# Graph network block: edge counts, head-softmax attention, convolution, gated relational layers

A Trainium2 kernel in Tile, and a series of changes to it. Each change is traced through the code, then its result is given.

The kernel counts edges between 512 nodes by multiplying one-hot and sign rows of 128-edge chunks on TensorE, 132 chunks spread over four destination ranges whose chunk spans overlap, and accumulates each range in a pair of PSUM banks. While counting runs, it projects q, k and v and starts the first four of eight attention blocks, whose softmax runs over the eight heads; `basis_step` interleaves matmuls that combine relation weights into DRAM. After `edges.close()` the same PSUM and SBUF space serves the feed-forward, convolution, normalised-graph and two gated relational layers. Tiles come from pools whose tags share a fixed number of slots, and semaphores follow from the tracked reads and writes. `tc.keep_in_program_order` additionally pins chosen instructions to the order in which the code prints them.

## The inputs

The reference program's inputs, by name, type and shape:

~~~text
x: float32 [512, 512]
src: int32 [16896]
dst: int32 [16896]
edge_type_2: int32 [16896]
L0_gnn_Wq: float32 [512, 512]
L0_gnn_bq: float32 [512]
L0_gnn_Wk: float32 [512, 512]
L0_gnn_bk: float32 [512]
L0_gnn_Wv: float32 [512, 512]
L0_gnn_bv: float32 [512]
L0_gnn_Wo: float32 [512, 512]
L0_gnn_bo: float32 [512]
L0_gnn_W1: float32 [512, 1024]
L0_gnn_b1: float32 [1024]
L0_gnn_W2: float32 [1024, 512]
L0_gnn_b2: float32 [512]
L0_gnn_g1: float32 [512]
L0_gnn_be1: float32 [512]
L0_gnn_g2: float32 [512]
L0_gnn_be2: float32 [512]
L1_gnn_lin_W: float32 [512, 512]
L1_gnn_lin_b: float32 [512]
L1_gnn_lin_a: float32 [512]
L1_gnn_conv_W1: float32 [2, 512, 512]
L1_gnn_conv_b1: float32 [2, 512]
L1_gnn_conv_a: float32 [2]
L1_gnn_conv_W2: float32 [2, 512, 512]
L1_gnn_conv_b2: float32 [2, 512]
L1_gnn_bn_gamma: float32 [2, 512]
L1_gnn_bn_beta: float32 [2, 512]
L2_gnn_W: float32 [512, 512]
L2_gnn_b: float32 [512]
L3_gnn_basis1: float32 [30, 512, 512]
L3_gnn_att1: float32 [2, 30]
L3_gnn_gate_w1: float32 [2, 512, 1]
L3_gnn_root1: float32 [512, 512]
L3_gnn_bias1: float32 [512]
L3_gnn_basis2: float32 [30, 512, 512]
L3_gnn_att2: float32 [2, 30]
L3_gnn_gate_w2: float32 [2, 512, 1]
L3_gnn_root2: float32 [512, 512]
L3_gnn_bias2: float32 [512]
~~~

## The kernel

This version passes the check below.

~~~python
from contextlib import ExitStack
import concourse.bass as bass
import concourse.tile as tile
from concourse import mybir
from concourse.masks import make_identity
from concourse._compat import with_exitstack
F32 = mybir.dt.float32
F16 = mybir.dt.float16
BF16 = mybir.dt.bfloat16
I32 = mybir.dt.int32
F32R = mybir.dt.float32r
AF = mybir.ActivationFunctionType
ALU = mybir.AluOpType
AX = mybir.AxisListType
P = 128
N = 512
D = 512
T = N // P
E = 16896
NCH = E // P
H = 8
HD = D // H
NB = 30
KB = NB * T
RB = 4
G = 16
FEW = 4095
LESS = 2.0 ** -12
MARGIN = 2
SIGNED = (14, 24, 24, 24)
BEHIND = 6
AHEAD = 4
EPS = 1e-5
SLOPE = 0.01
FAR = -1e30
HALF = 1984 * LESS
ROUND = 1.5 * 2.0 ** 23
BQ, BK, B1, CB1, CB2, GAM, BET, GW1, GW2, NCOL = 0, 4, 8, 16, 24, 32, 40, 48, 56, 64
CA, AT1, AT2, NSC = 0, 2, 62, 122
ROWS = ["bv", "bo", "g1", "be1", "b2", "g2", "be2", "lin_b", "lin_a", "l2_b", "bias1", "bias2"]
class Stream:
    def __init__(self, loads, ahead):
        self.loads, self.tiles, self.at, self.ahead = loads, [], 0, ahead
        self.start(ahead)
    def start(self, upto):
        while len(self.tiles) < min(upto, len(self.loads)):
            self.tiles.append(self.loads[len(self.tiles)]())
    def take(self):
        self.at += 1
        self.start(self.at + self.ahead - 1)
        return self.tiles[self.at - 1]
@with_exitstack
def gnn_kernel(ctx: ExitStack, tc: tile.TileContext, out: bass.AP, a: dict):
    nc = tc.nc
    const = ctx.enter_context(tc.tile_pool(name="const", bufs=1))
    small = ctx.enter_context(tc.tile_pool(name="small", bufs=2))
    work = ctx.enter_context(tc.tile_pool(name="work", bufs=1))
    wpool = ctx.enter_context(tc.tile_pool(name="w", bufs=3))
    rpool = ctx.enter_context(tc.tile_pool(name="rows", bufs=5))
    spool = ctx.enter_context(tc.tile_pool(name="sums", bufs=2))
    bpool = ctx.enter_context(tc.tile_pool(name="basis", bufs=AHEAD))
    pbas = ctx.enter_context(tc.tile_pool(name="pbas", bufs=1, space=bass.MemoryType.PSUM))
    edges = ExitStack()
    psum = [edges.enter_context(tc.tile_pool(name="psum", bufs=1, space=bass.MemoryType.PSUM))]
    turn = [["ao", "ao", "ps"], 0]
    def bank(tag):
        return psum[-1].tile([P, 512], F32, tag=tag, name=tag, bufs={"cnt": 2, "ao": 2, "ps": 1, "acc": 4, "pr": 2, "pg": 1}[tag])
    def ps():
        turn[1] += 1
        return bank(turn[0][turn[1] % len(turn[0])])
    def big(tag):
        return work.tile([P, T, 512], F32, tag=tag, name="big" + tag)
    def nat(ap):
        return ap.rearrange("(k p) f -> p k f", p=P)
    ep = edges.enter_context(tc.tile_pool(name="edges", bufs=1))
    op = edges.enter_context(tc.tile_pool(name="onehot", bufs=BEHIND + 1))
    raw = ExitStack()
    rp = raw.enter_context(tc.tile_pool(name="raw", bufs=1))
    idx = rp.tile([P, 3, P], I32, name="idx")
    idx2 = rp.tile([NCH - P, 3, P], I32, name="idx2")
    for i, name in enumerate(("dst", "src", "edge_type_2")):
        nc.sync.dma_start(idx[:, i, :], a[name][0:P * P].rearrange("(c p) -> c p", p=P))
        nc.sync.dma_start(idx2[:, i, :], a[name][P * P:E].rearrange("(c p) -> c p", p=P))
    x = const.tile([P, T, D], F32, name="x")
    for t in range(T):
        nc.scalar.dma_start(x[:, t, :], a["x"][t * P:(t + 1) * P, :])
    ident = const.tile([P, P], F32, name="ident")
    make_identity(nc, ident)
    share = NCH // T
    span = [(max(0, share * t - MARGIN), min(NCH, share * t + share + MARGIN)) for t in range(T)]
    tiles_of = [[t for t in range(T) if span[t][0] <= c < span[t][1]] for c in range(NCH)]
    lim = rp.tile([P, 2, NCH], F32, name="lim")
    for c0 in range(NCH):
        if c0 and tiles_of[c0] == tiles_of[c0 - 1]:
            continue
        c1 = next((c for c in range(c0, NCH) if tiles_of[c] != tiles_of[c0]), NCH)
        nc.gpsimd.memset(lim[:, 0, c0:c1], float(P * tiles_of[c0][0]))
        nc.gpsimd.memset(lim[:, 1, c0:c1], float(P * tiles_of[c0][-1] + P))
    cols = const.tile([P, NCOL], F32, name="cols")
    nc.gpsimd.dma_start(cols, a["cols"])
    scal = const.tile([P, NSC], F32, name="scal")
    nc.gpsimd.dma_start(scal, a["scal"].to_broadcast([P, NSC]))
    it = rp.tile([P, N], I32, name="it")
    nc.gpsimd.iota(it, pattern=[[1, N]], base=0, channel_multiplier=0)
    Bc = [const.tile([P, T, N], F32, name=f"Bc{r}") for r in range(2)]
    zero = ep.tile([P, 512], F16, name="zero")
    nc.gpsimd.memset(zero, 0.0)
    apart = const.tile([P, T, N], BF16, name="apart")
    nc.gpsimd.memset(apart, 1.0)
    def w_load(ap, queue=nc.gpsimd):
        def load():
            t = wpool.tile([P, T, 512], F32, tag="w", name="w")
            queue.dma_start(t, nat(ap))
            return t
        return load
    weights = Stream(
        [w_load(a[n], nc.sync) for n in ("Wq", "Wk", "Wv")] + [w_load(a["Wo"])]
        + [w_load(a["W1"][:, 512 * i:512 * i + 512]) for i in range(2)]
        + [w_load(a["W2"][512 * i:512 * i + 512, :]) for i in range(2)]
        + [w_load(a["lin_WT"])]
        + [w_load(a[n][l]) for l in range(2) for n in ("conv_W1T", "conv_W2T")]
        + [w_load(a[n]) for n in ("l2_W", "root1", "root2")],
        2,
    )
    def row_load(i):
        def load():
            t = rpool.tile([P, 512], F32, tag="row", name="row")
            nc.gpsimd.dma_start(t, a["rows"][i:i + 1, :].to_broadcast([P, 512]))
            return t
        return load
    rows = Stream([row_load(i) for i in range(len(ROWS))], 4)
    def basis_load(l, n, g):
        def load():
            t = bpool.tile([KB, RB, 512], F32, tag="basis", name="basis")
            of = a[f"basis{l + 1}"].rearrange("b (q n j g) o -> (b q) n j g o", q=T, j=4, g=RB)
            nc.sync.dma_start(t, of[:, n, :, g, :])
            return t
        return load
    bases = Stream([basis_load(l, n, g) for l in range(2) for n in range(P // G) for g in range(RB)], 0)
    bases.ahead = AHEAD
    dram = ctx.enter_context(tc.tile_pool(name="dram", bufs=1, space=bass.MemoryType.DRAM))
    summed = [dram.tile([P // G, P, 512], F32, name=f"summed{l}") for l in range(2)]
    wide = [const.tile([P, 64], F32, name=f"wide{l}") for l in range(2)]
    sums = []
    def basis_step(n=1):
        for _ in range(n):
            if bases.at == 2 * P // RB:
                return
            l, at = divmod(bases.at, P // RB)
            t = bases.take()
            n, g = divmod(at, RB)
            if g == 0:
                sums[:] = [pbas.tile([P, 512], F32, tag="bas", name="bas")]
            for j in range(4):
                tc.keep_in_program_order(nc.tensor.matmul(
                    sums[0][32 * j:32 * j + 32, :], lhsT=wide[l][:KB, 24 - 8 * g:56 - 8 * g],
                    rhs=t[:, j, :], start=(g == 0), stop=(g == RB - 1)))
            if g == RB - 1:
                o = spool.tile([P, 512], F32, tag="sums", name="sums")
                nc.scalar.copy(o, sums[0])
                nc.scalar.dma_start(summed[l][n], o)
    def wrel_load(l, r):
        def load():
            t = late.tile([P, T, 512], F32, tag="wrel", name="wrel", bufs=2)
            of = summed[l].rearrange("n (x m) o -> (n x) m o", m=2 * T)
            nc.gpsimd.dma_start(t, of[:, T * r:T * r + T, :])
            return t
        return load
    eps = const.tile([P, 1], F32, name="eps")
    nc.vector.memset(eps, EPS)
    ones = const.tile([P, 1], F32, name="ones")
    nc.vector.memset(ones, 1.0)
    def select():
        vi = rp.tile([P, NB], I32, name="vi")
        nc.gpsimd.iota(vi, pattern=[[-T, NB]], base=0, channel_multiplier=1)
        qi = rp.tile([P, T], I32, name="qi")
        nc.gpsimd.iota(qi, pattern=[[1, T]], base=0, channel_multiplier=0)
        v = rp.tile([P, NB], F32, name="v")
        nc.vector.tensor_copy(v, vi)
        q4 = rp.tile([P, T], F32, name="q4")
        nc.vector.tensor_copy(q4, qi)
        low = rp.tile([P, NB], F32, name="low")
        nc.vector.tensor_scalar(low, v, 0.0, None, op0=ALU.is_ge)
        sel = rp.tile([P, NB], F32, name="sel")
        nc.vector.scalar_tensor_tensor(sel, v, float(T - 1), low, op0=ALU.is_le, op1=ALU.mult)
        pick = rp.tile([P, 5, NB], F32, name="pick")
        nc.vector.tensor_mul(pick[:, 0, :], v, sel)
        att = scal[:, AT1:AT1 + 4 * NB].rearrange("p (x b) -> p x b", b=NB)
        nc.vector.tensor_mul(pick[:, 1:5, :], att, sel[:, None, :].to_broadcast([P, 4, NB]))
        got = rp.tile([P, 5], F32, name="got")
        nc.vector.tensor_reduce(got, pick, AX.X, ALU.add)
        isq = rp.tile([P, T], F32, name="isq")
        nc.vector.tensor_scalar(isq, q4, got[:, 0:1], None, op0=ALU.is_equal)
        for l in range(2):
            nc.gpsimd.memset(wide[l], 0.0)
            for r in range(2):
                at = 1 + 2 * l + r
                nc.vector.tensor_scalar(wide[l][:, 24 + T * r:24 + T * r + T], isq, got[:, at:at + 1], None,
                                        op0=ALU.mult)
    def product(p, pairs):
        for i, (lhsT, rhs) in enumerate(pairs):
            nc.tensor.matmul(p, lhsT=lhsT, rhs=rhs, start=(i == 0), stop=(i == len(pairs) - 1))
    def ts(i):
        return slice(i * P, (i + 1) * P)
    def on(ins):
        return tc.keep_in_program_order(ins)
    def flip(src, s, dst=None):
        p = ps()
        for k in range(T):
            nc.tensor.transpose(p[:, ts(k)], src[:, s, ts(k)], ident)
        p = p.rearrange("q (k n) -> q k n", k=T)
        if dst is None:
            return p
        nc.scalar.copy(dst[:, :, ts(s)], p)
    def stat(name, n=1):
        return small.tile([P, n], F32, name=name, bufs=3)
    def stats(v):
        st = stat("st", 6)
        nc.vector.bn_stats(st, v)
        mv = stat("mv", 2)
        nc.vector.bn_aggr(mv, st)
        sd = stat("sd")
        nc.scalar.activation(sd, mv[:, 1:2], AF.Sqrt, bias=eps)
        rstd = stat("rstd")
        nc.vector.reciprocal(rstd, sd)
        return mv[:, 0:1], rstd
    def norm_relu(to, v):
        mean, rstd = stats(v)
        nm = stat("nm")
        nc.vector.tensor_scalar(nm, mean, rstd, -1.0, op0=ALU.mult, op1=ALU.mult)
        nc.scalar.activation(to, v, AF.Relu, bias=nm, scale=rstd)
    def norm_affine(v, g, b):
        mean, rstd = stats(v)
        nc.vector.scalar_tensor_tensor(v, v, mean, g, op0=ALU.subtract, op1=ALU.mult)
        nc.vector.scalar_tensor_tensor(v, v, rstd, b, op0=ALU.mult, op1=ALU.add)
    far_off = const.tile([P, P], BF16, name="far_off")
    nc.vector.tensor_scalar(far_off, ident, FAR, None, op0=ALU.mult)
    deg = const.tile([P, T], F32, name="deg")
    iot = ep.tile([P, N], F16, name="iot")
    nc.vector.tensor_copy(iot, it)
    key = ep.tile([P, 4, NCH], F32, name="key")
    p = ps()
    pk = p[:, :3 * NCH].rearrange("p (i c) -> p i c", i=3)
    for ix, c0 in ((idx, 0), (idx2, P)):
        n = ix.shape[0]
        kn = rp.tile([n, 3, P], F32, name=f"kn{c0}")
        nc.vector.tensor_copy(kn, ix)
        for i in range(3):
            nc.tensor.transpose(pk[:, i, c0:c0 + n], kn[:, i, :], ident[:n, :n])
    nc.vector.tensor_copy(key[:, 0:2, :], pk[:, 0:2, :])
    nc.vector.tensor_scalar(key[:, 2, :], pk[:, 2, :], 0.0, LESS, op0=ALU.is_equal, op1=ALU.max)
    nc.vector.tensor_scalar(key[:, 3, :], key[:, 1, :], -1.0, 0.5, op0=ALU.mult, op1=ALU.add)
    stray = ep.tile([P, NCH], F32, name="stray")
    flag = const.tile([1, 1], I32, name="flag")
    few = const.tile([1, 1], I32, name="few")
    def look_for_strays():
        over = rp.tile([P, NCH], F32, name="over")
        nc.vector.tensor_tensor(stray, key[:, 0, :], lim[:, 0, :], ALU.is_lt)
        nc.vector.tensor_tensor(over, key[:, 0, :], lim[:, 1, :], ALU.is_ge)
        nc.vector.tensor_add(stray, stray, over)
        some = rp.tile([P, 1], F32, name="some")
        nc.vector.tensor_reduce(some, stray, AX.X, ALU.max)
        p = ps()
        nc.tensor.matmul(p[0:1, 0:1], lhsT=some, rhs=ones, start=True, stop=True)
        nc.vector.tensor_copy(flag, p[0:1, 0:1])
    strayed = dram.tile([2, P, T * N], F32, name="strayed")
    def count_strays():
        far = ep.tile([P, 3, NCH], F32, name="far")
        for r in range(2):
            nc.vector.scalar_tensor_tensor(far[:, r, :], key[:, 0, :], 1.0, stray, op0=ALU.add, op1=ALU.mult)
            kind = small.tile([P, N], F32, name="u")
            nc.vector.tensor_scalar(kind[:, :NCH], key[:, 2, :], 1.0, None, op0=(ALU.is_equal, ALU.not_equal)[r])
            nc.vector.tensor_mul(far[:, r, :], far[:, r, :], kind[:, :NCH])
            nc.vector.memset(Bc[r], 0.0)
        nc.vector.tensor_scalar(far[:, 2, :], key[:, 1, :], 1.0, None, op0=ALU.add)
        nc.vector.tensor_scalar(far, far, -1.0, None, op0=ALU.add)
        with tc.For_i(0, NCH, 1):
            hs = op.tile([P, N], F16, name="hs")
            nc.vector.tensor_scalar(hs, iot, far[:, 2, 0:1], None, op0=ALU.is_equal)
            for t in range(T):
                for r in range(2):
                    hd = op.tile([P, 2 * P], F16, name="hd")
                    nc.vector.tensor_scalar(hd[:, :P], iot[:, ts(t)], far[:, r, 0:1], None, op0=ALU.is_equal)
                    p = bank("ps")
                    nc.tensor.matmul(p, lhsT=hd[:, :P], rhs=hs, start=True, stop=True)
                    nc.vector.tensor_add(Bc[r][:, t, :], Bc[r][:, t, :], p)
            step = small.tile([P, N], F32, name="u")[:, :3 * (NCH - 1)].rearrange("p (i c) -> p i c", i=3)
            nc.vector.tensor_copy(step, far[:, :, 1:])
            nc.vector.tensor_copy(far[:, :, :NCH - 1], step)
        for t in range(T):
            some = small.tile([P, N], F32, name="u")
            nc.vector.tensor_add(some, Bc[0][:, t, :], Bc[1][:, t, :])
            nc.vector.tensor_scalar(apart[:, t, :], some, 0.0, None, op0=ALU.is_equal)
        for r in range(2):
            nc.gpsimd.dma_start(strayed[r], Bc[r].rearrange("p t n -> p (t n)"))
    look_for_strays()
    strays = nc.values_load(flag[0:1, 0:1])
    with tc.If(strays > 0):
        count_strays()
    bases.start(AHEAD)
    made = {}
    made["h"], made["hT"] = big("A"), big("B")
    for t in range(T):
        norm_relu(made["h"][:, t, :], x[:, t, :])
    for t in range(T):
        flip(made["h"], t, made["hT"])
    def project_T(at, tag, name):
        w = weights.take()
        o = made[name] = big(tag)
        for m in range(T):
            p = ps()
            product(p, [(w[:, k, ts(m)], made["hT"][:, k, :]) for k in range(T)])
            nc.scalar.activation(o[:, m, :], p, AF.Identity, bias=cols[:, at + m:at + m + 1])
            yield
    def project_v():
        w = weights.take()
        v = made["v"] = big("E")
        bv = rows.take()
        for t in range(T):
            p = ps()
            for k in range(T):
                on(nc.tensor.matmul(p, lhsT=made["hT"][:, k, ts(t)], rhs=w[:, k, :], start=(k == 0), stop=(k == T - 1)))
            on(nc.vector.tensor_add(v[:, t, :], p, bv))
            yield
    signed = [{c0 + i for i in range(c1 - c0) if (i + 1) * SIGNED[t] // (c1 - c0) > i * SIGNED[t] // (c1 - c0)}
              for t, (c0, c1) in enumerate(span)]
    bank_of = {}
    for t in range(T):
        for c in range(*span[t]):
            bank_of.setdefault(c, 0 if c in signed[t] else 1)
    in_bank = [[[c for c in range(*span[t]) if bank_of[c] == b] for b in range(2)] for t in range(T)]
    assert all(len(cs) <= 31 for pair in in_bank for cs in pair)
    kept = {}
    def rows_of(c, keep=on):
        if c in kept:
            return
        w = P * len(tiles_of[c])
        both = "2" if w > P else ""
        hd = op.tile([P, 2 * P], F16, name="hd", tag="hd" + both, bufs=4 if both else BEHIND + 1)
        keep(nc.vector.tensor_scalar(hd[:, :w], iot[:, P * tiles_of[c][0]:P * tiles_of[c][0] + w], key[:, 0, c:c + 1],
                                     key[:, 2, c:c + 1], op0=ALU.is_equal, op1=ALU.mult))
        hs = op.tile([P, N], F16, name="hs", tag="hs" + both, bufs=4 if both else BEHIND + 1)
        if bank_of[c] == 0:
            keep(nc.scalar.activation(hs, iot, AF.Sign, bias=key[:, 3, c:c + 1]))
        else:
            keep(nc.vector.tensor_scalar(hs, iot, key[:, 1, c:c + 1], None, op0=ALU.is_equal))
        kept[c] = hd, hs
    def count(c, t, cnt, keep=on):
        hd, hs = kept[c] if t < tiles_of[c][-1] else kept.pop(c)
        b = bank_of[c]
        keep(nc.tensor.matmul(cnt[b], lhsT=hd[:, ts(t - tiles_of[c][0])], rhs=hs,
                              start=(c == in_bank[t][b][0]), stop=(c == in_bank[t][b][-1])))
    def counted(t, cnt):
        left = ep.tile([P, N + 1], F32, name="left")
        on(nc.scalar.copy(left[:, 1:], cnt[0]))
        on(nc.scalar.activation(left[:, 0:1], cnt[0][:, N - 1:N], AF.Copy, scale=-1.0))
        on(nc.scalar.copy(Bc[1][:, t, :], cnt[1]))
        on(nc.vector.tensor_sub(Bc[0][:, t, :], cnt[0], left[:, :N]))
        for held in (cnt[1], Bc[0][:, t, :]):
            on(nc.vector.scalar_tensor_tensor(apart[:, t, :], held, 0.0, apart[:, t, :],
                                              op0=ALU.is_equal, op1=ALU.mult))
    def typed(t, rest):
        for b in range(2):
            v, u = Bc[b][:, t, :], rest[b][:, t, :]
            tc.keep_in_program_order(
                nc.vector.tensor_scalar(u, v, (0.5, 1.0)[b], -HALF, op0=ALU.mult, op1=ALU.add))
            nc.vector.tensor_scalar(v, u, ROUND, -ROUND, op0=ALU.add, op1=ALU.add)
            nc.vector.tensor_sub(u, u, v)
        nc.vector.tensor_add(rest[0][:, t, :], rest[0][:, t, :], rest[1][:, t, :])
        nc.vector.tensor_add(Bc[0][:, t, :], Bc[0][:, t, :], Bc[1][:, t, :])
        nc.vector.tensor_scalar(Bc[1][:, t, :], rest[0][:, t, :], 1 / LESS, 2 * HALF / LESS, op0=ALU.mult, op1=ALU.add)
    def transposed(t):
        total = small.tile([P, N], F32, name="u")
        nc.vector.tensor_add(total, Bc[0][:, t, :], Bc[1][:, t, :])
        loops = small.tile([P, N], F32, name="z")
        nc.scalar.activation(loops, total, AF.Copy, accum_out=deg[:, t:t + 1])
        p = ps()
        for s in range(T):
            nc.tensor.transpose(p[:, ts(s)], total[:, ts(s)], ident)
        nc.scalar.copy(Cl[:, :, ts(t)], p.rearrange("p (s n) -> p s n", s=T))
        nc.vector.tensor_add(Cl[:, t, ts(t)], Cl[:, t, ts(t)], ident)
    NH = N // 2
    ao = {}
    pool = []
    def heads():
        for q in range(2):
            for b in range(2):
                for i in range(2):
                    yield 4 * q + 2 * b + i, 2 * q + i, b
    class Block:
        def __init__(self, part, mt):
            self.part, self.mt, self.ns = part, mt, slice(part * NH, (part + 1) * NH)
        def scores(self):
            qT, kT = made["q"], made["k"]
            self.sc = pool[0].tile([P, H, NH], F32, name="sc")
            for q in range(2):
                p = psum[0].tile([P, 2, 2, NH], F32, tag="sc", name="psc", bufs=1)
                for b in range(2):
                    on(nc.tensor.matmul(
                        p[:, b], lhsT=far_off, rhs=apart[:, self.mt, None, self.ns].to_broadcast([P, 2, NH]),
                        start=True, stop=False))
                for i in range(2):
                    for b in range(2):
                        bs = slice(HD * b, HD * b + HD)
                        on(nc.tensor.matmul(p[:, b, i, :], lhsT=kT[bs, 2 * q + i, ts(self.mt)],
                                            rhs=qT[bs, 2 * q + i, self.ns], start=False, stop=(i == 1)))
                on(nc.scalar.copy(self.sc[:, 4 * q:4 * q + 4, :], p.rearrange("p b i n -> p (b i) n")))
        def shift(self):
            sc = self.sc
            half = pool[0].tile([P, H // 2, NH], F32, name="half", bufs=1)
            on(nc.vector.tensor_max(half, sc[:, 0:4, :], sc[:, 4:8, :]))
            on(nc.vector.tensor_max(half[:, 0:2, :], half[:, 0:2, :], half[:, 2:4, :]))
            on(nc.vector.tensor_max(half[:, 0, :], half[:, 0, :], half[:, 1, :]))
            on(nc.vector.tensor_sub(sc, sc, half[:, 0:1, :].to_broadcast([P, H, NH])))
            on(nc.scalar.activation(sc, sc, AF.Exp, scale=HD ** -0.5))
        def sums(self):
            self.total = bank("ps")[:, :NH]
            for j in range(H):
                on(nc.tensor.matmul(self.total, lhsT=ident, rhs=self.sc[:, j, :], start=(j == 0), stop=(j == H - 1)))
        def weigh(self):
            rec = pool[0].tile([P, NH], F32, name="rec", bufs=2)
            on(nc.vector.reciprocal(rec, self.total))
            on(nc.vector.tensor_mul(self.sc, self.sc, rec[:, None, :].to_broadcast([P, H, NH])))
        def values(self):
            part, mt = self.part, self.mt
            if mt == 0:
                ao[part] = [bank(("ao", "cnt")[part]) for _ in range(2)]
                for j in range(2):
                    on(nc.tensor.matmul(ao[part][j], lhsT=zero[:, :P], rhs=zero, start=True, stop=False))
            for s, hp, b in heads():
                on(nc.tensor.matmul(
                    ao[part][hp // 2][HD * b:HD * b + HD, hp % 2 * NH:hp % 2 * NH + NH],
                    lhsT=made["v"][:, mt, (2 * hp + b) * HD:(2 * hp + b + 1) * HD], rhs=self.sc[:, s, :],
                    start=False, stop=False))
            if mt == T - 1:
                for j in range(2):
                    on(nc.tensor.matmul(ao[part][j], lhsT=zero[:, :P], rhs=zero, start=False, stop=True))
                    on(nc.scalar.copy(aoT[:, 2 * j:2 * j + 2, self.ns],
                                      ao[part][j].rearrange("p (i n) -> p i n", i=2)))
    def chain(*gens):
        for g in gens:
            yield from g
    def advance(gen, n=1):
        for _ in range(n):
            next(gen, None)
    proj = chain(project_T(BQ, "C", "q"), project_T(BK, "D", "k"))
    cnt = [bank("cnt") for _ in range(2)]
    for n, c in enumerate(range(*span[0])):
        rows_of(c, lambda ins: ins)
        count(c, 0, cnt, lambda ins: ins)
        if n == 11:
            select()
            raw.close()
            pool.append(edges.enter_context(tc.tile_pool(name="attn", bufs=3)))
        if n % 4 == 3:
            advance(proj)
        if n % 6 == 4 and n > 16:
            basis_step()
    for _ in proj:
        pass
    counted(0, cnt)
    proj_v = project_v()
    advance(proj_v)
    blocks = [Block(part, mt) for part in range(2) for mt in range(T)]
    blocks[0].scores()
    ahead = [(t, c) for t in range(1, T) for c in range(*span[t])]
    for _, c in ahead[:BEHIND]:
        rows_of(c)
    for n, (t, c) in enumerate(ahead):
        at = c - span[t][0]
        if at == 0:
            cnt = [bank("cnt") for _ in range(2)]
        count(c, t, cnt)
        if n + BEHIND < len(ahead):
            rows_of(ahead[n + BEHIND][1])
        if t > 1 and at == 1:
            blocks[t - 2].weigh()
        if at == 8:
            blocks[t - 1].shift()
        if t == 1 and at in (2, 12):
            advance(proj_v)
        if t == 2 and at == 12:
            advance(proj_v)
        if t > 1 and at == 15:
            blocks[t - 2].values()
        if at == 22:
            blocks[t - 1].sums()
        if at in (5, 18, 30):
            basis_step()
        if c == span[t][1] - 1:
            counted(t, cnt)
            basis_step(2)
            blocks[t].scores()
            turn[0] = ["ps"]
    aoT = big("B")
    for j in range(3, 8):
        if j > 3:
            blocks[j - 2].values()
        if j + 1 < len(blocks):
            blocks[j + 1].scores()
        else:
            basis_step(1)
        blocks[j].shift()
        basis_step(1)
        blocks[j - 1].weigh()
        blocks[j].sums()
    blocks[7].weigh()
    blocks[6].values()
    basis_step(2)
    blocks[7].values()
    edges.close()
    psum.append(ctx.enter_context(tc.tile_pool(name="psum2", bufs=1, space=bass.MemoryType.PSUM)))
    turn[0] = ["pr", "pr", "pg"]
    late = ctx.enter_context(tc.tile_pool(name="late", bufs=1))
    Cl = late.tile([P, T, N], F32, name="Cl")
    h = made["h"]
    def rounded(counts, tag):
        r = late.tile([P, T, N], F32R, tag=tag, name=tag)
        for t in range(T):
            nc.gpsimd.tensor_copy(r[:, t, :], counts[:, t, :])
        return counts, r
    def parts(hi, lo):
        return [late.tile([P, T, 512], F32R, tag=t, name=t) if t in "FG" else
                work.tile([P, T, 512], F32R, tag=t, name="big" + t) for t in (hi, lo)]
    def f32(v):
        return v.bitcast(F32)
    def exactly(emit):
        with tc.If(made["few"] > 0) as branch:
            emit(lambda v: v, 1)
        with branch.Else():
            emit(f32, 0)
    def settle(l, h2T, m, xn):
        if l == 0:
            p = flip(h2T, m)
            nc.scalar.copy(xn[0][:, :, ts(m)], p)
            nc.vector.tensor_sub(xn[1][:, :, ts(m)], p, f32(xn[0][:, :, ts(m)]))
        else:
            nc.vector.tensor_add(x[:, :, ts(m)], x[:, :, ts(m)], flip(h2T, m))
    w = weights.take()
    bo, g1, be1 = (rows.take() for _ in range(3))
    h1, h1T = big("C"), big("D")
    for t in range(T):
        p = ps()
        product(p, [(aoT[:, k, ts(t)], w[:, k, :]) for k in range(T)])
        v = h1[:, t, :]
        nc.vector.tensor_add(v, p, bo)
        nc.vector.tensor_add(v, v, h[:, t, :])
        norm_affine(v, g1, be1)
        if t:
            flip(h1, t - 1, h1T)
            basis_step(1)
    rest = [late.tile([P, T, N], F32, tag="wrel", name="rest", bufs=2) for _ in range(2)]
    for t in range(T):
        typed(t, rest)
    strays = nc.values_load(flag[0:1, 0:1], engines=[mybir.EngineType.Pool])
    with tc.If(strays > 0):
        for r in range(2):
            for t in range(T):
                some = late.tile([P, N], F32, name="some")
                nc.gpsimd.dma_start(some, strayed[r, :, t * N:(t + 1) * N])
                nc.gpsimd.tensor_add(Bc[r][:, t, :], Bc[r][:, t, :], some)
    w = [weights.take(), weights.take()]
    ff = [big("E"), big("B")]
    for half in range(2):
        ns = slice(half * NH, (half + 1) * NH)
        for i in range(2):
            for m in range(T):
                p = ps()
                product(p[:, :NH], [(w[i][:, k, ts(m)], h1T[:, k, ns]) for k in range(T)])
                at = B1 + T * i + m
                nc.scalar.activation(ff[i][:, m, ns], p[:, :NH], AF.Relu, bias=cols[:, at:at + 1])
                if half == 0 and i == 0 and m == 2:
                    flip(h1, T - 1, h1T)
            basis_step(1 + i)
    w = [weights.take(), weights.take()]
    b2, g2, be2 = (rows.take() for _ in range(3))
    y, hT = big("A"), big("D")
    for t in range(T):
        p = ps()
        product(p, [(ff[i][:, k, ts(t)], w[i][:, k, :]) for i in range(2) for k in range(T)])
        v = y[:, t, :]
        nc.vector.tensor_add(v, p, b2)
        nc.vector.tensor_add(v, v, h1[:, t, :])
        norm_affine(v, g2, be2)
        nc.vector.tensor_add(x[:, t, :], x[:, t, :], v)
        norm_relu(v, x[:, t, :])
        if t > 1:
            flip(y, t - 2, hT)
        transposed(t)
        basis_step(1)
    high = small.tile([P, T], F32, name="high", bufs=1)
    nc.vector.tensor_scalar(high, deg, float(FEW - 1), None, op0=ALU.is_gt)
    p = ps()
    nc.tensor.matmul(p[0:1, 0:T], lhsT=ones, rhs=high, start=True, stop=True)
    sum4 = small.tile([P, 1], F32, name="sum4", bufs=1)
    nc.vector.tensor_reduce(sum4[0:1, :], p[0:1, 0:T], AX.X, ALU.add)
    nc.vector.tensor_scalar(few, sum4[0:1, :], 0.0, None, op0=ALU.is_equal)
    sd = stat("sd4", T)
    nc.scalar.activation(sd, deg, AF.Sqrt, bias=ones)
    dinv = const.tile([P, T], F32, name="dinv")
    nc.vector.reciprocal(dinv, sd)
    made["few"] = nc.values_load(few[0:1, 0:1], engines=[mybir.EngineType.PE])
    Clx = rounded(Cl, "R0")
    w = weights.take()
    lin_b, lin_a = rows.take(), rows.take()
    xn = parts("C", "F")
    acc = [bank("acc") for _ in range(T)]
    def gather(ks):
        def emit(f, c):
            for k in ks:
                for m in range(T):
                    for i in range(2):
                        nc.tensor.matmul(acc[m], lhsT=f(xn[i][:, k, ts(m)]), rhs=Clx[c][:, k, :],
                                         start=(k == 0 and i == 0), stop=(k == T - 1 and i == 1))
        exactly(emit)
    for t in range(T):
        if t == 3:
            flip(y, 3, hT)
            gather((0,))
        p = ps()
        product(p, [(hT[:, k, ts(t)], w[:, k, :]) for k in range(T)])
        if t == 0:
            flip(y, 2, hT)
        z = small.tile([P, 512], F32, name="z")
        nc.vector.tensor_add(z, p, lin_b)
        u = small.tile([P, 512], F32, name="u")
        nc.vector.scalar_tensor_tensor(u, z, 0.0, lin_a, op0=ALU.min, op1=ALU.mult)
        nc.vector.scalar_tensor_tensor(u, z, 0.0, u, op0=ALU.max, op1=ALU.add)
        nc.scalar.copy(xn[0][:, t, :], u)
        nc.vector.tensor_sub(xn[1][:, t, :], u, f32(xn[0][:, t, :]))
        basis_step(t % 2)
    gather((1, 2, 3))
    for l in range(2):
        aT = big("E")
        if l:
            acc = [bank("acc") for _ in range(T)]
            def emit(f, c):
                for m in range(T):
                    product(acc[m], [(f(xn[i][:, k, ts(m)]), Clx[c][:, k, :]) for k in range(T) for i in range(2)])
            exactly(emit)
        for m in range(T):
            p = acc[m]
            if m % 2:
                nc.vector.tensor_copy(aT[:, m, :], p)
            else:
                nc.scalar.copy(aT[:, m, :], p)
        w = weights.take()
        h1T = big("B")
        for m in range(T):
            p = ps()
            product(p, [(w[:, k, ts(m)], aT[:, k, :]) for k in range(T)])
            at = CB1 + T * l + m
            z = small.tile([P, 512], F32, name="z")
            nc.scalar.activation(z, p, AF.Identity, bias=cols[:, at:at + 1])
            u = small.tile([P, 512], F32, name="u")
            nc.vector.tensor_scalar(u, z, 0.0, scal[:, CA + l:CA + l + 1], op0=ALU.min, op1=ALU.mult)
            nc.vector.scalar_tensor_tensor(h1T[:, m, :], z, 0.0, u, op0=ALU.max, op1=ALU.add)
            basis_step(m % 2)
        w = weights.take()
        h2T = big("D")
        if l == 0:
            xn = parts("A", "G")
        for m in range(T):
            p = ps()
            product(p, [(w[:, k, ts(m)], h1T[:, k, :]) for k in range(T)])
            at = CB2 + T * l + m
            v = h2T[:, m, :]
            nc.scalar.activation(v, p, AF.Identity, bias=cols[:, at:at + 1])
            mean, rstd = stats(v)
            at = T * l + m
            sg = stat("sg")
            nc.vector.tensor_mul(sg, rstd, cols[:, GAM + at:GAM + at + 1])
            off = stat("off")
            nc.vector.tensor_mul(off, mean, sg)
            nc.vector.tensor_sub(off, cols[:, BET + at:BET + at + 1], off)
            nc.scalar.activation(v, v, AF.Relu, bias=off, scale=sg)
            if m > 1:
                settle(l, h2T, m - 2, xn)
            basis_step(m % 2)
        if l == 0:
            settle(l, h2T, 2, xn)
            basis_step(2)
            settle(l, h2T, 3, xn)
        else:
            basis_step(1)
            settle(l, h2T, 2, xn)
            basis_step(2)
            settle(l, h2T, 3, xn)
            basis_step(2)
    h, hT = big("A"), big("B")
    w = weights.take()
    hs = parts("C", "F")
    for t in range(T):
        norm_relu(h[:, t, :], x[:, t, :])
    for t in range(T):
        flip(h, t, hT)
        p = ps()
        product(p, [(hT[:, k, ts(t)], w[:, k, :]) for k in range(T)])
        nc.scalar.activation(hs[0][:, t, :], p, AF.Copy, scale=dinv[:, t:t + 1])
        nc.vector.scalar_tensor_tensor(hs[1][:, t, :], p, dinv[:, t:t + 1], f32(hs[0][:, t, :]),
                                       op0=ALU.mult, op1=ALU.subtract)
        basis_step(t % 2)
    l2_b, bias = rows.take(), rows.take()
    h = big("D")
    for t in range(T):
        p = ps()
        def emit(f, c):
            product(p, [(Clx[c][:, k, ts(t)], f(hs[i][:, k, :])) for k in range(T) for i in range(2)])
        exactly(emit)
        z = small.tile([P, 512], F32, name="z")
        nc.vector.scalar_tensor_tensor(z, p, dinv[:, t:t + 1], l2_b, op0=ALU.mult, op1=ALU.add)
        u = small.tile([P, 512], F32, name="u")
        nc.vector.scalar_tensor_tensor(u, z, SLOPE, z, op0=ALU.mult, op1=ALU.max)
        nc.vector.tensor_add(x[:, t, :], x[:, t, :], u)
        norm_relu(h[:, t, :], x[:, t, :])
        basis_step(t % 2)
    class Layer:
        def __init__(self, l, h, hT):
            self.h, self.hT, self.root = h, hT, weights.take()
            self.gw = cols[:, (GW1, GW2)[l]:(GW1, GW2)[l] + 8]
            self.gates = bank("pg")
            self.out = []
        def look(self, t):
            flip(self.h, t, self.hT)
            product(self.gates[:, 2 * t:2 * t + 2],
                    [(self.hT[:, k, ts(t)], self.gw[:, 2 * k:2 * k + 2]) for k in range(T)])
        def begin(self, t):
            self.out.append(bank("acc"))
            for k in range(T):
                nc.tensor.matmul(self.out[t], lhsT=self.hT[:, k, ts(t)], rhs=self.root[:, k, :],
                                 start=(k == 0), stop=False)
        def messages(self, tg, tu):
            gate = small.tile([P, T, 2], F32, name="gate")
            nc.scalar.activation(gate.rearrange("p t r -> p (t r)"), self.gates[:, :2 * T], AF.Sigmoid)
            g = [parts(*tags) for tags in tg]
            for r in range(2):
                for t in range(T):
                    v, by = self.h[:, t, :], gate[:, t, r:r + 1]
                    nc.scalar.activation(g[r][0][:, t, :], v, AF.Copy, scale=by)
                    nc.vector.scalar_tensor_tensor(g[r][1][:, t, :], v, by, f32(g[r][0][:, t, :]),
                                                   op0=ALU.mult, op1=ALU.subtract)
            self.uT = []
            turn[0] = ["pr", "pr", "pg"]
            for r in range(2):
                o = big(tu[r])
                for m in range(T):
                    p = ps()
                    def emit(f, c):
                        product(p, [(f(g[r][i][:, k, ts(m)]), Bcx[r][c][:, k, :])
                                    for k in range(T) for i in range(2)])
                    exactly(emit)
                    if m % 2:
                        nc.vector.tensor_copy(o[:, m, :], p)
                    else:
                        nc.scalar.copy(o[:, m, :], p)
                self.uT.append(o)
            turn[0] = ["pr"]
        def end(self, t, wrel):
            for r in range(2):
                for k in range(T):
                    nc.tensor.matmul(self.out[t], lhsT=self.uT[r][:, k, ts(t)], rhs=wrel[r][:, k, :],
                                     start=False, stop=(r == 1 and k == T - 1))
            return self.out[t]
    Bcx = [rounded(Bc[0], "R0"), rounded(Bc[1], "R1")]
    turn[0] = ["pr"]
    first = Layer(0, h, big("E"))
    first.look(0)
    first.look(1)
    first.begin(0)
    first.look(2)
    basis_step(1)
    first.look(3)
    for t in range(1, T):
        first.begin(t)
    first.messages(("AB", "GF"), "CD")
    basis_step(2 * P // RB)
    bias2 = rows.take()
    for t in range(T):
        nc.vector.tensor_add(x[:, t, :], x[:, t, :], bias2)
    wrel = [wrel_load(0, r)() for r in range(2)]
    second = Layer(1, big("A"), big("B"))
    for t in range(T):
        p = first.end(t, wrel)
        v = second.h[:, t, :]
        nc.vector.tensor_add(v, p, bias)
        nc.scalar.activation(v, v, AF.Relu)
        if t:
            second.look(t - 1)
        if t > 1:
            second.begin(t - 2)
    second.look(3)
    for t in (2, 3):
        second.begin(t)
    wrel = [wrel_load(1, r)() for r in range(2)]
    second.messages(("EF", "GD"), "CE")
    for t in range(T):
        p = second.end(t, wrel)
        o = small.tile([P, 512], F32, name="u")
        nc.vector.tensor_add(o, p, x[:, t, :])
        nc.sync.dma_start(out[ts(t), :], o)
_WHOLE = {"Wq": "L0_gnn_Wq", "Wk": "L0_gnn_Wk", "Wv": "L0_gnn_Wv", "Wo": "L0_gnn_Wo", "W1": "L0_gnn_W1",
          "W2": "L0_gnn_W2", "l2_W": "L2_gnn_W", "basis1": "L3_gnn_basis1", "basis2": "L3_gnn_basis2",
          "root1": "L3_gnn_root1", "root2": "L3_gnn_root2", "x": "x", "src": "src", "dst": "dst",
          "edge_type_2": "edge_type_2"}
_ROWS = {"bv": "L0_gnn_bv", "bo": "L0_gnn_bo", "g1": "L0_gnn_g1", "be1": "L0_gnn_be1", "b2": "L0_gnn_b2",
         "g2": "L0_gnn_g2", "be2": "L0_gnn_be2", "lin_b": "L1_gnn_lin_b", "lin_a": "L1_gnn_lin_a",
         "l2_b": "L2_gnn_b", "bias1": "L3_gnn_bias1", "bias2": "L3_gnn_bias2"}
_COLS = ["L0_gnn_bq", "L0_gnn_bk", "L0_gnn_b1", "L1_gnn_conv_b1", "L1_gnn_conv_b2", "L1_gnn_bn_gamma",
         "L1_gnn_bn_beta"]
def kernel(**inputs):
    import numpy as np
    import concourse.bacc as bacc
    from concourse.bass_utils import run_bass_kernel_spmd
    i = {k: np.asarray(v) for k, v in inputs.items()}
    laid = {k: i[v] for k, v in _WHOLE.items()}
    laid["lin_WT"] = i["L1_gnn_lin_W"].T
    laid["conv_W1T"] = i["L1_gnn_conv_W1"].transpose(0, 2, 1)
    laid["conv_W2T"] = i["L1_gnn_conv_W2"].transpose(0, 2, 1)
    laid["rows"] = np.stack([i[_ROWS[n]] for n in ROWS])
    over_p = [i[n].reshape(-1, P).T for n in _COLS]
    over_p += [i[f"L3_gnn_gate_w{l}"].reshape(2, T, P).transpose(2, 1, 0).reshape(P, 2 * T) for l in (1, 2)]
    laid["cols"] = np.concatenate(over_p, axis=1)
    laid["scal"] = np.concatenate(
        [i[n].reshape(-1) for n in ("L1_gnn_conv_a", "L3_gnn_att1", "L3_gnn_att2")])[None, :]
    nc = bacc.Bacc("TRN2", target_bir_lowering=False, num_devices=1)
    arrays, args = {}, {}
    for name, v in laid.items():
        v = np.ascontiguousarray(v)
        arrays[f"in_{name}"] = v
        args[name] = nc.dram_tensor(f"in_{name}", v.shape, mybir.dt.from_np(v.dtype), kind="ExternalInput").ap()
    res = nc.dram_tensor("res", (N, D), F32, kind="ExternalOutput").ap()
    with tile.TileContext(nc) as tc:
        gnn_kernel(tc, res, args)
    r = run_bass_kernel_spmd(nc, [arrays], core_ids=[0])
    return r.results[0]["res"]
~~~

## The check

Each version is built for the chip and then run in the instruction-level simulator with its race detector on. The run must end, and the outputs must be finite and agree with the reference within bounds. A version can fail by a data race (a PSUM bank conflict among them), a semaphore race, a deadlock, NaN or inf, wrong values, a read of memory that it has not written, or a refusal by the build. The simulator fills memory that was never written with NaN and refuses most reads of bytes that still belong to an earlier tile. Tile gives a tile its slot at its first write; tiles of one tag take their slots in the order in which the code first writes them, while other ready work may be reordered; a deadlock over slots is found when the kernel is built.

## Change 1, to the kernel above

~~~diff
--- before.py
+++ after.py
@@ -309,8 +309,9 @@
         o = made[name] = big(tag)
         for m in range(T):
             p = ps()
-            product(p, [(w[:, k, ts(m)], made["hT"][:, k, :]) for k in range(T)])
-            nc.scalar.activation(o[:, m, :], p, AF.Identity, bias=cols[:, at + m:at + m + 1])
+            for k in range(T):
+                on(nc.tensor.matmul(p, lhsT=w[:, k, ts(m)], rhs=made["hT"][:, k, :], start=(k == 0), stop=(k == T - 1)))
+            on(nc.scalar.activation(o[:, m, :], p, AF.Identity, bias=cols[:, at + m:at + m + 1]))
             yield
     def project_v():
         w = weights.take()
@@ -336,7 +337,7 @@
             return
         w = P * len(tiles_of[c])
         both = "2" if w > P else ""
-        hd = op.tile([P, 2 * P], F16, name="hd", tag="hd" + both, bufs=4 if both else BEHIND + 1)
+        hd = op.tile([P, w], F16, name="hd", tag="hd" + both, bufs=4 if both else BEHIND + 1)
         keep(nc.vector.tensor_scalar(hd[:, :w], iot[:, P * tiles_of[c][0]:P * tiles_of[c][0] + w], key[:, 0, c:c + 1],
                                      key[:, 2, c:c + 1], op0=ALU.is_equal, op1=ALU.mult))
         hs = op.tile([P, N], F16, name="hs", tag="hs" + both, bufs=4 if both else BEHIND + 1)
~~~

The matmuls and activation of `project_T` are now kept in program order, and `rows_of` allocates `hd` at width `w` instead of `2 * P`. Two things are to be checked: whether the ordered instructions of `project_T` can always obtain their `ps()` bank without a circular wait, and whether `hd` at width `w` covers every slice `count` reads, in slots shared with `count_strays`.

`project_T` advances at `n % 4 == 3`, n = 3 to 31, eight times for four q and four k steps. Each step takes one bank from `ps()`, writes it with four matmuls, reads it with one activation and only then yields, so a bank's last reader is printed before the next `ps()` call. In this loop `rows_of` and `count` get `lambda ins: ins`, and `count` uses `cnt` banks. The other ordered instructions are the three `basis_step` calls at n = 22, 28 and 34, all in the first group's `pbas` bank. No ordered instruction waits on one printed later, so no circle forms.

The spans are [0,35), [31,68), [64,101) and [97,132), so a chunk meets one or two ranges and `w` is 128 or 256. The `tensor_scalar` writes all of `hd[:, :w]`. `count` reads columns 0:128, and 128:256 only for two-range chunks, whose tag is `hd2`. Slots of tag `hd` are sized by its largest tile, the 512-byte one of `count_strays`; the 256-byte tile fits, with seven slots for both.

Verdict: it passes the check.

Result: the version passed the check.

## Change 2, on top of change 1

~~~diff
--- before.py
+++ after.py
@@ -27,7 +27,7 @@
 FEW = 4095
 LESS = 2.0 ** -12
 MARGIN = 2
-SIGNED = (14, 24, 24, 24)
+SIGNED = (18, 18, 18, 18)
 BEHIND = 6
 AHEAD = 4
 EPS = 1e-5
@@ -62,9 +62,13 @@
     pbas = ctx.enter_context(tc.tile_pool(name="pbas", bufs=1, space=bass.MemoryType.PSUM))
     edges = ExitStack()
     psum = [edges.enter_context(tc.tile_pool(name="psum", bufs=1, space=bass.MemoryType.PSUM))]
-    turn = [["ao", "ao", "ps"], 0]
+    turn = [["sc", "sc", "ps"], 0]
+    def pair():
+        return psum[0].tile([P, 2, 2, N // 2], F32, tag="sc", name="psc", bufs=2)
     def bank(tag):
-        return psum[-1].tile([P, 512], F32, tag=tag, name=tag, bufs={"cnt": 2, "ao": 2, "ps": 1, "acc": 4, "pr": 2, "pg": 1}[tag])
+        if tag == "sc":
+            return pair()[:, 0].rearrange("p i n -> p (i n)")
+        return psum[-1].tile([P, 512], F32, tag=tag, name=tag, bufs={"ao": 2, "ps": 1, "acc": 4, "pr": 2, "pg": 1}[tag])
     def ps():
         turn[1] += 1
         return bank(turn[0][turn[1] % len(turn[0])])
@@ -337,7 +341,7 @@
             return
         w = P * len(tiles_of[c])
         both = "2" if w > P else ""
-        hd = op.tile([P, w], F16, name="hd", tag="hd" + both, bufs=4 if both else BEHIND + 1)
+        hd = op.tile([P, 2 * P], F16, name="hd", tag="hd" + both, bufs=4 if both else BEHIND + 1)
         keep(nc.vector.tensor_scalar(hd[:, :w], iot[:, P * tiles_of[c][0]:P * tiles_of[c][0] + w], key[:, 0, c:c + 1],
                                      key[:, 2, c:c + 1], op0=ALU.is_equal, op1=ALU.mult))
         hs = op.tile([P, N], F16, name="hs", tag="hs" + both, bufs=4 if both else BEHIND + 1)
@@ -395,7 +399,7 @@
             qT, kT = made["q"], made["k"]
             self.sc = pool[0].tile([P, H, NH], F32, name="sc")
             for q in range(2):
-                p = psum[0].tile([P, 2, 2, NH], F32, tag="sc", name="psc", bufs=1)
+                p = pair()
                 for b in range(2):
                     on(nc.tensor.matmul(
                         p[:, b], lhsT=far_off, rhs=apart[:, self.mt, None, self.ns].to_broadcast([P, 2, NH]),
@@ -425,7 +429,7 @@
         def values(self):
             part, mt = self.part, self.mt
             if mt == 0:
-                ao[part] = [bank(("ao", "cnt")[part]) for _ in range(2)]
+                ao[part] = [bank("ao") for _ in range(2)]
                 for j in range(2):
                     on(nc.tensor.matmul(ao[part][j], lhsT=zero[:, :P], rhs=zero, start=True, stop=False))
             for s, hp, b in heads():
@@ -444,70 +448,51 @@
     def advance(gen, n=1):
         for _ in range(n):
             next(gen, None)
-    proj = chain(project_T(BQ, "C", "q"), project_T(BK, "D", "k"))
-    cnt = [bank("cnt") for _ in range(2)]
-    for n, c in enumerate(range(*span[0])):
-        rows_of(c, lambda ins: ins)
-        count(c, 0, cnt, lambda ins: ins)
+    proj = chain(project_T(BQ, "C", "q"), project_T(BK, "D", "k"), project_v())
+    blocks = [Block(part, mt) for part in range(2) for mt in range(T)]
+    order = [(t, c) for t in range(T) for c in range(*span[t])]
+    products = (4, 12, 22, 34, 43, 52, 62, 71, 84, 96, 108, 126)
+    groups = (27, 38, 48, 57, 67, 76, 86, 93, 102, 112, 119, 132, 139)
+    begun = {77: lambda: blocks[0].scores(), 84: lambda: blocks[0].shift(), 98: lambda: blocks[1].scores(),
+             104: lambda: blocks[0].sums(), 110: lambda: blocks[1].shift()}
+    loose = lambda ins: ins
+    for n, (t, c) in enumerate(order):
+        at = c - span[t][0]
+        keep = on if n > 10 else loose
+        if at == 0:
+            cnt = [bank("ao") for _ in range(2)]
+        if n == 0:
+            for _, ahead in order[:BEHIND]:
+                rows_of(ahead, keep)
+        count(c, t, cnt, keep)
+        if n + BEHIND < len(order):
+            rows_of(order[n + BEHIND][1], keep)
         if n == 11:
             select()
             raw.close()
-            pool.append(edges.enter_context(tc.tile_pool(name="attn", bufs=3)))
-        if n % 4 == 3:
+            pool.append(edges.enter_context(tc.tile_pool(name="attn", bufs=4)))
+            turn[0] = ["ps"]
+        if c == span[t][1] - 1:
+            counted(t, cnt)
+        if n in products:
             advance(proj)
-        if n % 6 == 4 and n > 16:
+        if n in groups:
             basis_step()
+        begun.get(n, lambda: None)()
     for _ in proj:
         pass
-    counted(0, cnt)
-    proj_v = project_v()
-    advance(proj_v)
-    blocks = [Block(part, mt) for part in range(2) for mt in range(T)]
-    blocks[0].scores()
-    ahead = [(t, c) for t in range(1, T) for c in range(*span[t])]
-    for _, c in ahead[:BEHIND]:
-        rows_of(c)
-    for n, (t, c) in enumerate(ahead):
-        at = c - span[t][0]
-        if at == 0:
-            cnt = [bank("cnt") for _ in range(2)]
-        count(c, t, cnt)
-        if n + BEHIND < len(ahead):
-            rows_of(ahead[n + BEHIND][1])
-        if t > 1 and at == 1:
-            blocks[t - 2].weigh()
-        if at == 8:
-            blocks[t - 1].shift()
-        if t == 1 and at in (2, 12):
-            advance(proj_v)
-        if t == 2 and at == 12:
-            advance(proj_v)
-        if t > 1 and at == 15:
-            blocks[t - 2].values()
-        if at == 22:
-            blocks[t - 1].sums()
-        if at in (5, 18, 30):
-            basis_step()
-        if c == span[t][1] - 1:
-            counted(t, cnt)
-            basis_step(2)
-            blocks[t].scores()
-            turn[0] = ["ps"]
     aoT = big("B")
-    for j in range(3, 8):
-        if j > 3:
-            blocks[j - 2].values()
+    for j, block in enumerate(blocks):
+        block.weigh()
+        if j + 2 < len(blocks):
+            blocks[j + 2].scores()
+        if j:
+            blocks[j - 1].values()
+        basis_step(1 if j + 2 < len(blocks) else 3)
         if j + 1 < len(blocks):
-            blocks[j + 1].scores()
-        else:
-            basis_step(1)
-        blocks[j].shift()
-        basis_step(1)
-        blocks[j - 1].weigh()
-        blocks[j].sums()
-    blocks[7].weigh()
-    blocks[6].values()
-    basis_step(2)
+            blocks[j + 1].sums()
+        if j + 2 < len(blocks):
+            blocks[j + 2].shift()
     blocks[7].values()
     edges.close()
     psum.append(ctx.enter_context(tc.tile_pool(name="psum2", bufs=1, space=bass.MemoryType.PSUM)))
~~~

The edge counting and the start of attention are rescheduled into one loop, `cnt` moves to the `ao` banks, `sc` gets two buffers, and `SIGNED` becomes even. Two things are to be checked: whether the `ao` banks pass from each `cnt` pair to the next and then to `ao[part]` after their last reads, and whether the single `ps` bank is free whenever `project_v` needs it around `blocks[0].sums()` and `weigh()`.

Each `cnt` pair takes the two `ao` banks at `at == 0`, and `counted(t, cnt)` emits every read of them before the next pair. `counted` for t = 3 precedes `blocks[0].values()`, and the copies in `blocks[3].values()` precede `ao[1]`. This place holds.

`blocks[0].sums()` at n = 104 fills the only `ps` bank, which the `reciprocal` in `weigh()` releases after the loop. `project_v` needs that bank at n = 108, and its ordered add stands ahead of that reciprocal: a deadlock. Slots are scheduled on leaving `tile.TileContext(nc)`, whereas pool space is settled inside `gnn_kernel`, so space is met first.

`attn` with `bufs=4` holds `sc` 4 × 8 KiB, `half` 4 KiB and `rec` 2 × 1 KiB: 38 KiB. Still open after `raw.close()` are const 30.2, small 8.9, work 40, w 24, rows 10, sums 4, basis 32, edges 8.2 and onehot 16.5, together about 173.8 KiB. The Trainium skill, "SBUF — State Buffer", leaves about 208 KiB usable. At most about 34.2 KiB remain, and `attn` does not fit.

Verdict: the build refuses it.

Result: the version was refused by the build.

~~~text
ValueError: Not enough space for pool "attn" with 38 kb per partition, max_allocated=0 in MemoryType.SB. There was 34.09375 kb per partition left
  Pool allocated at kernel.py:473
  line 819, in kernel: gnn_kernel(tc, res, args)
~~~

## Change 3, to the kernel above

~~~diff
--- before.py
+++ after.py
@@ -424,9 +424,9 @@
         def values(self):
             part, mt = self.part, self.mt
             if mt == 0:
-                ao[part] = [bank(("ao", "cnt")[part]) for _ in range(2)]
+                ao[part] = [bank("ao") for _ in range(2)]
                 for j in range(2):
-                    on(nc.tensor.matmul(ao[part][j], lhsT=zero[:, :P], rhs=zero, start=True, stop=False))
+                    on(nc.tensor.matmul(ao[part][j], lhsT=zero, rhs=zero[:, 0:1].to_broadcast([P, 512]), start=True, stop=False))
             for s, hp, b in heads():
                 on(nc.tensor.matmul(
                     ao[part][hp // 2][HD * b:HD * b + HD, hp % 2 * NH:hp % 2 * NH + NH],
@@ -434,7 +434,7 @@
                     start=False, stop=False))
             if mt == T - 1:
                 for j in range(2):
-                    on(nc.tensor.matmul(ao[part][j], lhsT=zero[:, :P], rhs=zero, start=False, stop=True))
+                    on(nc.tensor.matmul(ao[part][j], lhsT=zero, rhs=zero[:, 0:1].to_broadcast([P, 512]), start=False, stop=True))
                     on(nc.scalar.copy(aoT[:, 2 * j:2 * j + 2, self.ns],
                                       ao[part][j].rearrange("p (i n) -> p i n", i=2)))
     def chain(*gens):
@@ -638,6 +638,7 @@
                 for m in range(T):
                     product(acc[m], [(f(xn[i][:, k, ts(m)]), Clx[c][:, k, :]) for k in range(T) for i in range(2)])
             exactly(emit)
+            basis_step(1)
         for m in range(T):
             p = acc[m]
             if m % 2:
@@ -676,7 +677,8 @@
             nc.scalar.activation(v, v, AF.Relu, bias=off, scale=sg)
             if m > 1:
                 settle(l, h2T, m - 2, xn)
-            basis_step(m % 2)
+            if l == 0 and m == 1:
+                basis_step(1)
         if l == 0:
             settle(l, h2T, 2, xn)
             basis_step(2)
~~~

Both attention halves now accumulate in `ao` banks, the zero matmuls use all of `zero` as `lhsT` with a broadcast `rhs`, and some `basis_step` calls move. Two things are to be checked: whether `lhsT=zero` has a column count that the stationary operand and `ao[part][j]` accept, and whether the `ao[0]` banks are read out before `ao[1]` takes their slots.

`zero` is a `[P, 512]` tile, so `lhsT=zero` has 512 columns, while `ao[part][j]` is `bank("ao")` with 128 partitions. The Trainium skill, "TensorE: Matmul & The Clock Gate", gives a matmul as `lhsT.T @ rhs` with a 128×128 stationary operand. The output would need 512 partitions against 128. The broadcast `rhs` is sound: it gives 512 columns, one full bank.

The line under `if mt == 0:` is first emitted by `blocks[t - 2].values()` at `t` = 2 and `at == 15`, for block 0, and the mismatch arises there. The closing matmul under `if mt == T - 1:` has the same operand, but block 3 reaches it only in the later loop, at `j` = 5.

Tag `ao` has two slots, and `ps()` no longer draws on them once `turn[0] = ["ps"]` is set at the end of `t` = 1. `ao[0]` then takes both. Block 3 copies both into `aoT` at `j` = 5, and block 4 claims them for `ao[1]` at `j` = 6, so the handover holds. The stationary operand alone stops the build.

Verdict: the build refuses it.

Result: the version was refused by the build.

~~~text
AssertionError: matmul output partition dimension mismatch: expected 512 (lhsT free dimension), but got 128
  line 835, in kernel: gnn_kernel(tc, res, args)
  line 485, in gnn_kernel: blocks[t - 2].values()
  line 429, in values: on(nc.tensor.matmul(ao[part][j], lhsT=zero, rhs=zero[:, 0:1].to_broadcast([P, 512]), start=True, stop=False))
~~~

## Change 4, to the kernel above

~~~diff
--- before.py
+++ after.py
@@ -279,10 +279,10 @@
             nc.vector.tensor_scalar(hs, iot, far[:, 2, 0:1], None, op0=ALU.is_equal)
             for t in range(T):
                 for r in range(2):
-                    hd = op.tile([P, 2 * P], F16, name="hd")
-                    nc.vector.tensor_scalar(hd[:, :P], iot[:, ts(t)], far[:, r, 0:1], None, op0=ALU.is_equal)
+                    hd = op.tile([P, P], F16, name="hd")
+                    nc.vector.tensor_scalar(hd, iot[:, ts(t)], far[:, r, 0:1], None, op0=ALU.is_equal)
                     p = bank("ps")
-                    nc.tensor.matmul(p, lhsT=hd[:, :P], rhs=hs, start=True, stop=True)
+                    nc.tensor.matmul(p, lhsT=hd, rhs=hs, start=True, stop=True)
                     nc.vector.tensor_add(Bc[r][:, t, :], Bc[r][:, t, :], p)
             step = small.tile([P, N], F32, name="u")[:, :3 * (NCH - 1)].rearrange("p (i c) -> p i c", i=3)
             nc.vector.tensor_copy(step, far[:, :, 1:])
~~~

In `count_strays`, `hd` is allocated at `P` columns instead of `2 * P`, and is written and read whole. Two things are to be checked: whether the slots of tag `hd`, shared with the wider tiles of `rows_of`, remain large enough and correctly released for both shapes, and whether the whole `hd` is written by `tensor_scalar` and matches the 128 partitions of `p` as `lhsT`.

Tag `hd` is used by `count_strays` and by `rows_of` for one-range chunks; two-range chunks use `hd2`. Pool `onehot` has `bufs=BEHIND + 1`, and `rows_of` passes the same value for `hd`, so both see seven slots. A tag's slot is sized by its largest tile: 512 bytes for `[P, 2 * P]` in F16, of which the new tile takes 256. One loop trip makes 4 × 2 = 8 such tiles, each read by one matmul printed right after its write. The eighth reuses the first one's slot after that matmul, and `rows_of` comes later in the code. The slots hold both shapes.

The `tensor_scalar` takes `iot[:, ts(t)]`, 128 columns, and writes `hd`, 128 columns, so no byte of the tile stays unwritten. With `lhsT=hd` the contraction runs over 128 partitions, and the 128 columns give the 128 partitions of `p`. `hs` has 512 columns, which fill the one F32 bank of `bank("ps")`. The following `tensor_add` reads `p` before the next matmul takes that bank, so the stray counts keep their values.

Verdict: it passes the check.

Result: the version passed the check.
